# A change to a kernel

A Trainium2 kernel in raw Bass. Each change is traced through the code before it is run; then its result is given, and at the end why.

## The inputs

From the reference program:

~~~python
kernel_name = 'mk_perceiver_d4_seqx_r8_809cb6'
~~~

The reference program's inputs, by name, type and shape:

~~~text
x: float32 [2, 128, 256]
ctx_2048: float32 [2, 2048, 256]
mask_BxS2_bk0: bool [2, 2048]
mask_BxSxS2_ff0: float32 [2, 128, 2048]
L0_attn_norm1_w: float32 [256]
L0_attn_wq: float32 [256, 128]
L0_attn_wk: float32 [256, 128]
L0_attn_wv: float32 [256, 256]
L0_attn_w_ig: float32 [256, 8]
L0_attn_b_ig: float32 [8]
L0_attn_w_fg: float32 [256, 8]
L0_attn_b_fg: float32 [8]
L0_attn_w_og: float32 [256, 256]
L0_attn_mh_w: float32 [256]
L0_attn_w_out: float32 [256, 256]
L0_attn_norm2_w: float32 [256]
L0_attn_w_gate: float32 [256, 1024]
L0_attn_w_up: float32 [256, 1024]
L0_attn_w_down: float32 [1024, 256]
L0_ffn_wg: float32 [16, 256]
L0_ffn_shared_w1: float32 [512, 256]
L0_ffn_shared_w3: float32 [512, 256]
L0_ffn_shared_w2: float32 [256, 512]
L0_ffn_expert_w1: float32 [16, 256, 256]
L0_ffn_expert_w3: float32 [16, 256, 256]
L0_ffn_expert_w2: float32 [16, 256, 256]
L1_attn_w_qkv: float32 [768, 256]
L1_attn_b_qkv: float32 [768]
L1_attn_w_out: float32 [256, 256]
L1_attn_b_out: float32 [256]
L1_ffn_weight: float32 [256, 256]
L1_ffn_bias: float32 [256]
L2_xattn_wq: float32 [256, 256]
L2_xattn_bq: float32 [256]
L2_xattn_wk: float32 [256, 256]
L2_xattn_bk: float32 [256]
L2_xattn_wv: float32 [256, 256]
L2_xattn_bv: float32 [256]
L2_xattn_wo: float32 [256, 256]
L2_xattn_bo: float32 [256]
L2_attn_Wq: float32 [256, 256]
L2_attn_Wk: float32 [256, 64]
L2_attn_Wv: float32 [256, 64]
L2_attn_Wo: float32 [256, 256]
L2_ffn_factors: float32 [8, 256, 256]
L2_ffn_bias: float32 [256]
L3_xattn_wq: float32 [256, 2048]
L3_xattn_wk: float32 [256, 512]
L3_xattn_wv: float32 [256, 512]
L3_xattn_wo: float32 [2048, 256]
L3_xattn_wk_ctx: float32 [256, 512]
L3_xattn_wv_ctx: float32 [256, 512]
L3_xattn_q_norm_w: float32 [128]
L3_xattn_k_norm_w: float32 [128]
L3_attn_Wq: float32 [256, 256]
L3_attn_bq: float32 [256]
L3_attn_Wk: float32 [256, 128]
L3_attn_bk: float32 [128]
L3_attn_Wv: float32 [256, 128]
L3_attn_bv: float32 [128]
L3_attn_Wo: float32 [256, 256]
L3_attn_bo: float32 [256]
L3_attn_lq1: float32 [8]
L3_attn_lk1: float32 [8]
L3_attn_lq2: float32 [8]
L3_attn_lk2: float32 [8]
L3_attn_g_subln: float32 [16]
L3_ffn_w_gating: float32 [2, 256, 1024]
L3_ffn_w_linear: float32 [1024, 256]
~~~

## The kernel

This version passes the check below. Parts that the changes do not touch are left out, as marked.

~~~python
from contextlib import ExitStack
import concourse.bass as bass
from concourse import mybir
F32 = mybir.dt.float32
BF16 = mybir.dt.bfloat16
U8 = mybir.dt.uint8
ALU = mybir.AluOpType
ACT = mybir.ActivationFunctionType
AX = mybir.AxisListType
P = 128
B = 2
D = 256
DC = D // P
TOK = B * P
M = 2048
MC = M // P
VH = 8 * 17
BIG = 1e30
# ... lines 19 to 27 left out
    def step(self, ins):
        self.k += 1
        ins.then_inc(self.sem, 1)
        self.eng.wait_ge(self.sem, self.value())
# ... lines 32 to 53 left out
        self.ap, self.at, o = ap, {}, 0
# ... lines 55 to 57 left out
    def __call__(self, name, chunks=None):
# ... lines 59 to 61 left out
class Core:
# ... lines 63 to 66 left out
        self.const = Cols(sb("const", width(CONST)), CONST)
# ... lines 68 to 73 left out
        self.vv = sb("vv", 4 * MC * VH)
        self.big = sb("big", 12288)
        self.prob = sb("prob", 2 * (M + P))
# ... lines 77 to 82 left out
        self.xT = sb("xT", B * D).rearrange("p (b c t) -> p b c t", b=B, c=DC)
        self.att = sb("att", B * D).rearrange("p (b d) -> p b d", b=B)
        self.attT = sb("attT", B * D).rearrange("p (b c t) -> p b c t", b=B, c=DC)
        self.qz = sb("qz", 8 * 256)
        self.st = sb("st", 128)
# ... lines 88 to 91 left out
        self.small = sb("small", 512)
        self.ident16 = sb("ident16", P, BF16)
        self.cw = sb("cw", B * BLOCKS_MOE)
        self.ps = ctx.enter_context(nc.psum_tensor("ps", [P, 8, 512], F32))
    def s(self, name):
        if name not in self.sems:
            self.sems[name] = self.ctx.enter_context(self.nc.semaphore(name))
        return self.sems[name]
    def bank(self, i, n=512, k=1):
        if k == 1:
            return self.ps[:, i, 0:n]
        return self.ps[:, i:i + k, :].rearrange("p a n -> p (a n)")[:, 0:n]
def bc(ap, axis, n):
    shape = list(ap.shape)
    shape.insert(axis, n)
    return ap.unsqueeze(axis).broadcast_to(shape)
# ... lines 108 to 115 left out
class Norm:
    @staticmethod
    def vector(k, dve, o, n):
        st = k.st[:, 0:16]
# ... lines 120 to 142 left out
def turn(k, pe, src, bank):
    for b in range(B):
        for c in range(DC):
            o = (b * DC + c) * P
            last = pe.transpose(k.ps[:, bank, o:o + P], src[:, b, c * P:c * P + P], k.const("ident"))
    return last
class Cross:
# ... lines 150 to 154 left out
        self.blocks, self.chunks = blocks, chunks
        self.nk = blocks[-1][1]
        self.turns = (chunks + 3) // 4
        self.query, self.keys, self.values, self.vw, self.scale = query, keys, values, vw, scale
        self.before_max, self.prepare, self.finish = before_max, prepare, finish
        self.prep_steps, self.finish_steps, self.max_steps = prep_steps, finish_steps, max_steps
    def s(self, what):
        return self.k.s(self.name + "_" + what)
    def loop(self, eng):
        return eng.Fori(0, self.groups)
    def prob(self, u):
        return self.k.prob[:, u % 2 * (M + P):u % 2 * (M + P) + self.nk]
    def tensor(self, pe):
        k = self.k
        if self.base == 0:
            pe.sem_inc(self.s("product"), 2)
        def body(g):
            pe.wait_ge(self.s("queries"), g + (self.base_groups + 1))
            for j in range(self.units + 1):
# ... lines 174 to 183 left out
                if j >= 1:
# ... lines 185 to 188 left out
                    for t in range(self.turns + 1):
                        if t < self.turns:
# ... lines 191 to 194 left out
                            last.then_inc(self.s("turned"), 1)
# ... lines 196 to 200 left out
                    last.then_inc(self.s("product"), 1)
        self.run(pe, body)
    def run(self, eng, body, order=None, per=0):
        self.now = 0
# ... lines 205 to 215 left out
    def scalar(self, act):
        k = self.k
        if self.base == 0:
            act.sem_inc(self.s("exp"), 1)
        def body(g):
            for j in range(self.units):
                u = g * self.units + (self.base + j)
                act.wait_ge(self.s("max"), u + 1)
                act.wait_ge(self.s("product"), u + 1)
                act.wait_ge(self.s("finished"), u + 1)
                act.activation(self.prob(j), k.bank(0, self.nk, 5), ACT.Exp, bias=k.st[:, 30 + j % 2:31 + j % 2],
                               scale=self.scale, accum_out=k.st[:, 32 + j % 2:33 + j % 2]).then_inc(self.s("exp"), 1)
        self.run(act, body)
    def vector(self, dve, o):
# ... lines 230 to 233 left out
        def body(g):
            if self.prepare is not None:
                self.prepare(dve, o, g)
                dve.sem_inc(self.s("queries"), 1)
            for j in range(self.units + 1):
                if j < self.units:
                    u = g * self.units + (self.base + j)
                    parts = [(0, 1024), (1024, self.nk)]
                    for h, (lo, hi) in enumerate(parts):
                        dve.wait_ge(self.s("scores"), u * 2 + h + 1)
# ... lines 244 to 247 left out
                if j >= 1:
                    v = g * self.units + (self.base + j - 1)
                    for t in range(self.turns):
                        dve.wait_ge(self.s("turned"), v * self.turns + t + 1)
                        lo, hi = 512 * t, min(512 * t + 512, self.nk)
                        dve.tensor_copy(k.probT[:, lo:hi], k.ps[:, 5 + t % 2, 0:hi - lo]).then_inc(self.s("probT"), 1)
                    dve.wait_ge(self.s("exp"), v + 2)
                    i = (j - 1) % 2
                    o.step(dve.reciprocal(k.st[:, 34 + i:35 + i], k.st[:, 32 + i:33 + i]))
                    dve.wait_ge(self.s("product"), v + 3)
                    self.finish(dve, o, g, j - 1, k.ps[:, 7, 0:self.vw], k.st[:, 34 + i:35 + i]).then_inc(self.s("finished"), 1)
# ... lines 259 to 268 left out
        o.step(dve.tensor_tensor_reduce(out=s, in0=s, in1=mask(g, j, lo, hi), scale=1.0, scalar=-3e38,
                                        op0=ALU.add, op1=ALU.max, accum_out=out))
    return before_max
def layer0_cross(k):
    bias = k.big[:, 0:B * M].rearrange("p (b m) -> p b m", b=B)
    kt = k.kt.rearrange("p (b c m) -> p b c m", b=B, c=DC)
    vv = k.vv.rearrange("p (b c m h n) -> p b c m h n", b=B, c=DC, m=MC, h=8)
# ... lines 276 to 279 left out
    cross = Cross(
        k, "c", 1, B, [(i * 512, i * 512 + 512) for i in range(4)], MC,
        query=None, keys=lambda g, j, c, lo, hi: kt[:, j, c, lo:hi],
        values=lambda g, j, ch: vv[:, j, :, ch, :, 0:16], vw=D, scale=D ** -0.5,
# ... lines 284 to 289 left out
        last = pe.matmul(out, xT[:, b, c], w[:, c, 0:n], start=(c == 0), stop=(c == DC - 1))
# ... lines 291 to 293 left out
        last = pe.matmul(out, w[:, c, lo:lo + P], xT[:, :, c, :], start=(c == 0), stop=(c == DC - 1))
# ... lines 295 to 349 left out
    def add(self, dve, n, r, weight=None):
# ... lines 351 to 395 left out
class Mlstm:
    H, DK, DV = 8, 16, 32
    @staticmethod
    def vector(k, dve, o):
# ... lines 400 to 414 left out
        qz = k.qz.rearrange("p (h t) -> p h t", h=8)
        dve.tensor_tensor(qz, bc(k.ps[:, 0, 0:TOK], 1, 8), bc(k.const("heads16"), 2, TOK), ALU.mult).then_inc(s("m_q"), 1)
# ... lines 417 to 429 left out
        mx = k.small[:, 80:88]
# ... lines 431 to 435 left out
        for b in range(B):
# ... lines 437 to 453 left out
            dve.tensor_copy(k.probT[:, 0:1024], k.bank(1, 1024, 2)).then_inc(s("m_ctc"), 1)
# ... lines 455 to 479 left out
    def gpsimd(k, pool, o):
        s = k.s
        for n in range(3):
            pool.wait_ge(s("sum_squares"), n + 1)
            if n == 1:
                rsqrt_pool(k, pool, o, k.small[:, 120:136], k.small[:, 104:120], 1 / 32, 1e-6, 16).then_inc(s("sum_roots"), 1)
            else:
                rsqrt_pool(k, pool, o, k.st[:, 38:40], k.st[:, 36:38], 1 / D, 1e-6, 2).then_inc(s("sum_roots"), 1)
    @staticmethod
    def scalar(k, act, o):
        s = k.s
        for n in range(3):
            if n == 1:
                act.wait_ge(s("m_proj"), 1)
                act.copy(k.attT.rearrange("p b c t -> p (b c t)")[:, 0:TOK], k.ps[:, 3, 0:256]).then_inc(s("m_copied"), 1)
                act.wait_ge(s("m_proj"), 2)
                act.copy(k.hT[:, 0:512], k.ps[:, 1, :]).then_inc(s("m_copied"), 1)
                act.wait_ge(s("m_proj"), 3)
                act.activation(k.sg[:, 0:512], k.ps[:, 2, :], ACT.Exp, scale=-1.0).then_inc(s("m_copied"), 1)
# ... lines 499 to 502 left out
                act.activation(e, g[:, :, 8:16], ACT.Exp, scale=-15.0).then_inc(s("m_expf"), 1)
                act.wait_ge(s("m_1e"), 1)
                act.activation(e, e, ACT.Ln).then_inc(s("m_l"), 1)
                for b in range(B):
                    act.wait_ge(s("m_dm"), b + 1)
                    act.activation(k.big[:, 1024:2048], k.big[:, 1024:2048], ACT.Exp)
                    act.activation(k.small[:, 88:96], k.small[:, 88:96], ACT.Exp).then_inc(s("m_smat"), 1)
            act.wait_ge(s("m_turned"), n + 1)
            act.copy(k.xT.rearrange("p b c t -> p (b c t)"), k.bank(7)).then_inc(s("m_xT"), 1)
    @staticmethod
    def tensor(k, pe):
        s, w = k.s, k.w0
        def turned(n):
            pe.wait_ge(s("m_hin"), n + 1)
            turn(k, pe, k.att, 7).then_inc(s("m_turned"), 1)
# ... lines 518 to 521 left out
        project_T(k, pe, k.ps[:, 3, 0:256], k.xT, w("wk", DC), 0).then_inc(s("m_proj"), 1)
# ... lines 523 to 530 left out
        qz = k.qz.rearrange("p (h t) -> p h t", h=8)
        kT = k.attT.rearrange("p b c t -> p (b c t)")
        pe.wait_ge(s("m_l"), 1)
        pe.matmul(k.ps[:, 5, 32:48], k.const("upto"), k.small[:, 32:48], start=True, stop=True).then_inc(s("m_nf"), 1)
# ... lines 535 to 566 left out
class Router:
    @staticmethod
    def tensor(k, pe, n):
        pe.wait_ge(k.s("xT"), turned_norms(n))
# ... lines 571 to 605 left out
    def scalar(k, act):
        act.wait_ge(k.s("logits_less_max"), 1)
        act.activation(k.small[:, 288:320], k.small[:, 288:320], ACT.Exp).then_inc(k.s("router_exp"), 1)
# ... lines 609 to 611 left out
class Dense:
    @staticmethod
    def tensor(k, pe):
        s, w = k.s, k.w1
        pe.wait_ge(s("w12_in"), 32)
        pe.wait_ge(s("xT"), turned_norms(4))
# ... lines 618 to 641 left out
        turn(k, pe, k.att, 7).then_inc(s("att_turned"), 1)
# ... lines 643 to 647 left out
    def scalar(k, act):
# ... lines 649 to 651 left out
        for a in range(2):
            for c in range(2):
                i = a * 2 + c
                last = act.activation(k.qz[:, i * TOK:(i + 1) * TOK], k.ps[:, a, c * TOK:(c + 1) * TOK], ACT.Identity,
                                      bias=w("b_qk")[:, i:i + 1])
        last.then_inc(s("d_qk_sb"), 1)
        act.wait_ge(s("d_less"), 1)
        act.activation(k.sg[:, 0:TOK], k.sg[:, 0:TOK], ACT.Exp, scale=D ** -0.5).then_inc(s("d_p"), 1)
        act.wait_ge(s("att_turned"), 1)
        act.copy(flat(k.attT), k.bank(7)).then_inc(s("attT"), 1)
    @staticmethod
    def vector(k, dve, o):
# ... lines 664 to 673 left out
        dve.tensor_tensor(p, sc, bc(m, 2, P), ALU.subtract).then_inc(s("d_less"), 1)
# ... lines 675 to 683 left out
class Quant:
# ... lines 685 to 705 left out
    def weights_tensor(k, pe):
# ... lines 707 to 715 left out
        pe.matmul(k.ps[:, 5, 0:256], k.const("ones"), k.probT[:, 512:768], start=True, stop=True).then_inc(s("quant_t"), 1)
    @staticmethod
    def weights_scalar(k, act):
# ... lines 719 to 721 left out
        act.copy(flat(k.qwrow), k.bank(4, 768, 2)).then_inc(s("quant_ready"), 1)
# ... lines 723 to 734 left out
        o.step(dve.tensor_reduce(sx, src, AX.X, ALU.max, apply_absolute_value=True))
# ... lines 736 to 751 left out
    def gpsimd(k, pool, o):
        pool.wait_ge(k.s("sum_squares"), 4)
        rsqrt_pool(k, pool, o, k.st[:, 38:40], k.st[:, 36:38], 1 / D, 1e-8, 2).then_inc(k.s("sum_roots"), 1)
    @staticmethod
    def tensor(k, pe, n):
        s = k.s
        pe.wait_ge(s("quant_x"), n + 1)
        turn(k, pe, k.att, 7).then_inc(s("quant_turned"), 1)
# ... lines 760 to 766 left out
    def scalar(k, act, n):
        act.wait_ge(k.s("quant_turned"), n + 1)
        act.copy(flat(k.xq), k.bank(7)).then_inc(k.s("quant_xq"), 1)
class Context2:
# ... lines 771 to 805 left out
    def scalar(self, act):
# ... lines 807 to 810 left out
        with act.Fori(0, 4) as i:
            for b in range(B):
                act.wait_ge(s("p2_k"), i * 2 + (b + 1))
                for o in range(2):
                    last = act.activation(k.kt[:, bass.ds(i * 512 + (b * 2 + o) * M, 512)], k.ps[:, 4 * b + o, :], ACT.Identity,
                                          bias=k.w2("bk")[:, o:o + 1])
                last.then_inc(s("p2_k_sb"), 1)
    def vector(self, dve, o):
# ... lines 819 to 821 left out
        vv = k.vv.rearrange("p (b c m h n) -> p b c m h n", b=B, c=DC, m=MC, h=8)
# ... lines 823 to 836 left out
class Heads:
# ... lines 838 to 842 left out
    def s(self, what):
        return self.k.s("heads_" + what)
    def tensor(self, pe, values):
        k = self.k
        qz = k.qz.rearrange("p (s h t) -> p s h t", s=2, h=8)
        n = len(self.units)
        def scores(i):
            half, _, b, _ = self.units[i]
            pe.wait_ge(self.s("qz"), self.base + i + 1)
# ... lines 852 to 856 left out
            last.then_inc(self.s("scores"), 1)
        def turned(j):
            pe.wait_ge(self.s("exp"), self.base + j + 1)
# ... lines 860 to 864 left out
            last.then_inc(self.s("turned"), 1)
        def product(j):
            _, _, b, vcol = self.units[j]
            pe.wait_ge(self.s("probT"), self.base + j + 1)
            if j >= 1:
                pe.wait_ge(self.s("out"), self.base + j)
            for h in range(8):
                last = pe.matmul(k.ps[:, 6, h * self.dv:(h + 1) * self.dv], k.probT[:, h * P:(h + 1) * P],
                                 values(b, vcol(h)), start=True, stop=True)
            last.then_inc(self.s("product"), 1)
# ... lines 875 to 882 left out
    def scalar(self, act):
        k = self.k
        for i in range(len(self.units)):
            e = k.prob[:, i % 2 * 1024:(i % 2 + 1) * 1024]
            act.wait_ge(self.s("masked"), self.base + i + 1)
            act.activation(e, e, ACT.Exp).then_inc(self.s("exp"), 1)
    def vector(self, dve, o, out):
        k = self.k
        qz = k.qz.rearrange("p (s h t) -> p s h t", s=2, h=8)
        m = k.small[:, 340:348]
        n = len(self.units)
        def queries(i):
            half, head, b, _ = self.units[i]
            if i >= 2:
                dve.wait_ge(self.s("scores"), self.base + i - 1)
            dve.tensor_tensor(qz[:, i % 2], bc(self.q[:, half, b * P:(b + 1) * P], 1, 8), bc(self.heads[:, head:head + 8], 2, P),
                              ALU.mult).then_inc(self.s("qz"), 1)
        queries(0)
        queries(1)
        for i in range(n + 2):
            if i < n:
                if i >= 2:
                    dve.wait_ge(self.s("turned"), self.base + i - 1)
                e = k.prob[:, i % 2 * 1024:(i % 2 + 1) * 1024].rearrange("p (h t) -> p h t", h=8)
                dve.wait_ge(self.s("scores"), self.base + i + 1)
                o.step(dve.tensor_tensor(e, k.bank(2 * (i % 2), 1024, 2).rearrange("p (h t) -> p h t", h=8), bc(k.const("neg"), 1, 8), ALU.add))
                o.step(dve.tensor_reduce(m, e, AX.X, ALU.max))
                dve.tensor_tensor(e, e, bc(m, 2, P), ALU.subtract).then_inc(self.s("masked"), 1)
            if i >= 2:
                j = i - 2
                d = k.small[:, 348 + j % 2 * 8:356 + j % 2 * 8]
                dve.wait_ge(self.s("product"), self.base + j + 1)
                dve.tensor_tensor(out(j).rearrange("p (h d) -> p h d", h=8), k.ps[:, 6, 0:8 * self.dv].rearrange("p (h d) -> p h d", h=8),
                                  bc(d, 2, self.dv), ALU.mult).then_inc(self.s("out"), 1)
            if 1 <= i <= n:
                j = i - 1
                d = k.small[:, 348 + j % 2 * 8:356 + j % 2 * 8]
                dve.wait_ge(self.s("turned"), self.base + j + 1)
                dve.tensor_copy(k.probT[:, 0:1024], k.bank(4, 1024, 2)).then_inc(self.s("probT"), 1)
# ... lines 922 to 924 left out
            if i + 2 < n:
                queries(i + 2)
class Grouped:
    def __init__(self, k):
        self.k = k
        units = [(half, 0, b, lambda h, half=half: (half * 8 + h) // 4 * 16) for b in range(B) for half in range(2)]
        self.heads = Heads(k, k.const("heads16"), units, 16, 0)
        self.v = k.prob[:, 3072:3200].rearrange("p (b n) -> p b n", b=B)
    def tensor(self, pe):
        k, s, w = self.k, self.k.s, self.k.w2
        pe.wait_ge(s("xT"), turned_norms(7))
        for a, name in enumerate(("Wq", "Wk")):
            for c in range(2):
                last = project_T(k, pe, k.ps[:, a, c * TOK:(c + 1) * TOK], k.xT, w(name, DC), c * P)
            last.then_inc(s("g2_proj"), 1)
        for b in range(B):
            last = project(k, pe, k.ps[:, 2, b * 64:(b + 1) * 64], k.xT, b, w("Wv", DC), 64)
# ... lines 942 to 945 left out
        turn(k, pe, k.att, 7).then_inc(s("att_turned"), 1)
# ... lines 947 to 950 left out
    def scalar(self, act):
        k, s = self.k, self.k.s
        act.wait_ge(s("g2_proj"), 1)
        act.copy(flat(self.heads.q), k.bank(0)).then_inc(s("g2_q"), 1)
        act.wait_ge(s("g2_proj"), 2)
        act.copy(flat(self.heads.kk), k.bank(1))
        act.wait_ge(s("g2_proj"), 3)
        act.copy(flat(self.v), k.bank(2, 128)).then_inc(s("g2_sb"), 1)
        self.heads.scalar(act)
        act.wait_ge(s("att_turned"), 2)
        act.copy(flat(k.attT), k.bank(7)).then_inc(s("attT"), 1)
# ... lines 962 to 969 left out
class Split:
    def __init__(self, k, scratch):
        self.k, self.scratch = k, scratch
        self.parts = [[v[:, 768 * i:768 * i + 768].bitcast(BF16).rearrange("p (a m) -> p a m", a=3) for i in range(2)] for v in (k.qz, k.probT)]
        self.rest = [v[:, 1536:2048] for v in (k.qz, k.probT)]
# ... lines 975 to 981 left out
    def block(self, eng, o, layer, who, n):
        k, s = self.k, self.k.s
        i, b, c = self.shares[layer][who][n]
        before = n + (len(self.shares[0][who]) if layer else 0)
# ... lines 986 to 992 left out
        o.step(eng.tensor_tensor(rest, key, part[:, 0], ALU.subtract))
        o.step(eng.tensor_copy(part[:, 1], rest))
        o.step(eng.tensor_tensor(part[:, 2], rest, part[:, 1], ALU.subtract))
        return self.where(layer, who, n)
    def where(self, layer, who, n):
        i, b, c = self.shares[layer][who][n]
        before = n + (len(self.shares[0][who]) if layer else 0)
        return self.scratch[layer, b * DC + c].rearrange("a p m -> p a m")[:, :, i * 512:i * 512 + 512], self.parts[who][before % 2]
    def gpsimd(self, pool, o, layer):
        for n in range(len(self.shares[layer][1])):
            to, part = self.block(pool, o, layer, 1, n)
            pool.dma_start(to, part).then_inc(self.k.s("split_out1"), 16)
    def vector(self, dve, o, layer, n):
        self.block(dve, o, layer, 0, n)
        dve.sem_inc(self.k.s("split_ready"), 1)
    def store(self, queue, layer, n):
        queue.wait_ge(self.k.s("split_ready"), n + 1 + (len(self.shares[0][0]) if layer else 0))
        to, part = self.where(layer, 0, n)
        queue.dma_start(to, part).then_inc(self.k.s("split_out0"), 16)
# ... lines 1012 to 1018 stand in the diff
        self.rows = k.kt[:, 0:4096].bitcast(BF16).rearrange("p (s m) -> p s m", s=4)
# ... lines 1020 to 1026 stand in the diff
        return self.k.s("a_" + what)
    def at(self, what, count):
        return self.s(what), self.before.get(what, 0) + count
    def load_keys(self, sp, u):
        src = self.scratch[self.layer, u // 8]
        h = u % 8 * 16
        slot = self.rows[:, u % 4]
        for lo, parts in ((0, 3), (48, 2), (80, 1)):
            sp.dma_start(slot[lo:lo + 16 * parts, :], src[0:parts, h:h + 16, :].rearrange("a d m -> d a m")).then_inc(self.s(f"rows{u % 4}"), 16)
    def values(self, u, ch):
        lo = (u // 8 * MC + ch) * VH + u % 8 * 17
        return self.k.vv[:, lo:lo + 17]
    def split_queries(self, dve, o, source):
        for slot in range(2):
            dve.wait_ge(self.k.s(f"split_out{slot}"), Split.done(self.layer, slot))
        t0 = self.k.prob
        q, rest = t0[:, 0:512], t0[:, 512:1024]
        hi, mid, lo = (t0[:, 1024 + 256 * i:1280 + 256 * i].bitcast(BF16) for i in range(3))
        o.step(dve.tensor_scalar(q, flat(source), 0.25, None, ALU.mult))
        o.step(dve.tensor_copy(hi, q))
        o.step(dve.tensor_tensor(rest, q, hi, ALU.subtract))
        o.step(dve.tensor_copy(mid, rest))
        o.step(dve.tensor_tensor(lo, rest, mid, ALU.subtract))
        st = self.queries[:, 0:32 * P].rearrange("p (u n) -> p u n", n=P)
        for part, lo_, n in ((hi, 0, 3), (mid, 48, 2), (lo, 80, 1)):
            o.step(dve.tensor_copy(st[:, :, lo_:lo_ + 16 * n].rearrange("p u (d a) -> p u d a", a=n),
                                   bc(part.rearrange("p (u d) -> p u d", d=16), 3, n)))
# ... lines 1054 to 1065 stand in the diff
        for i in range(4):
            last = pe.matmul(k.ps[:, 7, P + 17 * i:P + 17 * i + 17], self.ot[:, i], self.sum4, start=True, stop=True)
        last.then_inc(self.s("gathered"), 1)
    def copy_product(self, act, u):
        act.wait_ge(*self.at("product", u + 1))
        if u >= 4:
            act.wait_ge(*self.at("gathered", u // 4))
# ... lines 1073 to 1097 stand in the diff
        two_ones = 1.0 + 0x3F80 / 2 ** 23
        o.step(pool.memset(k.kt[96:99, 0:4096], two_ones))
        pool.sem_inc(self.s("masks"), 1)
    def sync(self, sp, later):
        k = self.k
        for slot in range(2):
            sp.wait_ge(k.s(f"split_out{slot}"), Split.done(0, slot))
        for u in range(32):
            if u >= 4:
                sp.wait_ge(*self.at("keys_queries", 2 * (u - 3)))
            self.load_keys(sp, u)
            if u == 7:
                for to, source, loaded in later:
                    sp.dma_start(to, source).then_inc(k.s(loaded), 16)
    def tensor(self, pe):
        k, s = self.k, self.s
# ... lines 1114 to 1220 stand in the diff
        self.mask = mask
        self.turned = k.qz[:, 0:P].bitcast(BF16).rearrange("p (s t) -> p s t", s=2)
        self.p = [k.prob[:, 0:M], k.prob[:, M:2 * M], k.kt[:, 4096:4096 + M], k.kt[:, 4096 + M:4096 + 2 * M]]
        self.pT = k.big[:, 4096:8192].rearrange("p (s m) -> p s m", s=2)
        self.mx, self.nm = k.st[:, 48:52].rearrange("p (s h) -> p s h", s=2), k.st[:, 52:54]
    def sync(self, sp, later):
        k = self.k
        for slot in range(2):
            sp.wait_ge(k.s(f"split_out{slot}"), Split.done(1, slot))
        for u in range(32):
            if u >= 4:
                sp.wait_ge(*self.at("scores", 2 * (u - 3)))
            self.load_keys(sp, u)
            if u == 7:
                for to, source, loaded in later:
                    sp.dma_start(to, source).then_inc(k.s(loaded), 16)
    def tensor(self, pe):
        k, s = self.k, self.s
        def turn_next(u):
            pe.matmul(k.ps[0:96, 6, 0:P], self.queries[:, u * P:u * P + 96], k.ident16, start=True, stop=True).then_inc(s("turned"), 1)
        def scores(u, h):
            if u >= 1:
                pe.wait_ge(*self.at("reduced", 2 * u + h - 1))
            for n in (2 * h, 2 * h + 1):
                last = pe.matmul(k.ps[:, n, :], self.turned[0:96, u % 2], self.rows[0:96, u % 4, n * 512:(n + 1) * 512], start=True, stop=True)
            last.then_inc(s("scores"), 1)
        def turn_prob(u, n):
            if 4 * u + n >= 2:
                pe.wait_ge(*self.at(f"copied{n % 2}", 2 * u + n // 2))
            for ch in range(4):
                last = pe.transpose(k.ps[:, 4 + n % 2, ch * P:(ch + 1) * P], self.p[u % 4][:, (4 * n + ch) * P:(4 * n + ch + 1) * P], k.const("ident"))
            last.then_inc(s("prob_turned"), 1)
        pe.wait_ge(*self.at("queries", 1))
        turn_next(0)
        for t in range(35):
            if t < 32:
                pe.wait_ge(*self.at("turned_sb", t + 1))
                pe.wait_ge(*self.at(f"rows{t % 4}", 48 * (t // 4 + 1)))
                scores(t, 0)
            if 2 <= t < 34:
                pe.wait_ge(*self.at("exp", 2 * (t - 2) + 2))
                turn_prob(t - 2, 0)
                turn_prob(t - 2, 1)
            if t < 32:
                scores(t, 1)
            if t < 31:
                turn_next(t + 1)
            if t >= 3:
                u = t - 3
                for half in range(2):
                    pe.wait_ge(*self.at(f"copied{half}", 2 * u + 2))
                if u >= 1:
# ... lines 1273 to 1280 stand in the diff
            if t >= 3 and t % 4 == 2:
                self.gather(pe, (t - 6) // 4)
    def copy_prob(self, copy, eng, u, n):
        eng.wait_ge(*self.at("prob_turned", 4 * u + n + 1))
        if u >= 2:
            eng.wait_ge(*self.at("product", u - 1))
        copy(self.pT[:, u % 2, 512 * n:512 * n + 512], self.k.ps[:, 4 + n % 2, :]).then_inc(self.s(f"copied{n % 2}"), 1)
    def scalar(self, act):
        k, s = self.k, self.s
        def turned(u):
            act.wait_ge(*self.at("turned", u + 1))
            if u >= 2:
                act.wait_ge(*self.at("scores", 2 * u - 2))
            act.copy(self.turned[0:96, u % 2], k.ps[0:96, 6, 0:P]).then_inc(s("turned_sb"), 1)
        def exp(u, h):
            e = self.p[u % 4][:, h * 1024:(h + 1) * 1024]
            act.activation(e, e, ACT.Exp, bias=self.nm[:, u % 2:u % 2 + 1]).then_inc(s("exp"), 1)
        turned(0)
        for t in range(35):
            if 1 <= t < 33:
                act.wait_ge(*self.at("shift", t))
                exp(t - 1, 0)
            if 2 <= t < 34:
                self.copy_prob(act.copy, act, t - 2, 0)
            if t < 31:
                turned(t + 1)
            if 1 <= t < 33:
                exp(t - 1, 1)
            if t >= 3:
                self.copy_product(act, t - 3)
            if 2 <= t < 34:
                self.copy_prob(act.copy, act, t - 2, 2)
    def vector(self, dve, o):
        k, s = self.k, self.s
        self.split_queries(dve, o, k.att)
        dve.sem_inc(s("queries"), 1)
        def masked(u, h):
            dve.wait_ge(*self.at("scores", 2 * u + h + 1))
            if u >= 4 and h == 0:
                dve.wait_ge(*self.at("prob_turned", 4 * (u - 3)))
            dve.tensor_tensor_reduce(out=self.p[u % 4][:, h * 1024:(h + 1) * 1024], in0=k.bank(2 * h, 1024, 2),
                                     in1=self.mask[:, u // 16, h * 1024:(h + 1) * 1024], scale=1.0, scalar=-3e38,
                                     op0=ALU.add, op1=ALU.max, accum_out=self.mx[:, u % 2, h:h + 1]).then_inc(s("reduced"), 1)
        for t in range(35):
            if t < 32:
                if t >= 2:
                    dve.wait_ge(*self.at("shift", t - 1))
# ... lines 1328 to 1330 left out
            if t < 32:
                masked(t, 1)
                dve.wait_ge(*self.at("reduced", 2 * t + 2))
                if t >= 2:
                    dve.wait_ge(*self.at("exp", 2 * (t - 2) + 2))
                dve.tensor_reduce(self.nm[:, t % 2:t % 2 + 1], self.mx[:, t % 2], AX.X, ALU.max, negate=True).then_inc(s("shift"), 1)
            if 2 <= t < 34:
                self.copy_prob(dve.tensor_copy, dve, t - 2, 3)
            if t >= 6 and t % 4 == 2:
                self.normalize(dve, o, (t - 6) // 4)
QH, KVH, DH = 16, 4, 128
class Wide:
    def __init__(self, k):
# ... lines 1344 to 1353 left out
        self.heads = k.prob[:, 0:20 * DH]
        self.turned = w2[:, 0:20 * DH]
        self.ssq = k.small[:, 380:400]
        self.rs = k.small[:, 400:420]
        self.cross = [self.make(b) for b in range(B)]
    def make(self, b):
        k = self.k
        def prepare(dve, o, g):
            o.step(dve.tensor_copy(self.qs, k.qz[:, bass.ds(g * 512, 512)]))
        def keys(g, j, c, lo, hi):
            return k.kt[:, bass.ds(g * M + lo, hi - lo)] if lo < M else self.ks[:, bass.ds(g * P, P)]
        def values(g, j, ch):
            return k.vv[:, bass.ds(g * M + ch * P, P)] if ch < MC else self.vs[:, bass.ds(g * P, P)]
        def before_max(dve, o, g, j, lo, hi, out):
# ... lines 1368 to 1390 left out
    def context_tensor(self, pe, b):
        k, s = self.k, self.k.s
        wk, wv = self.kv("wk_ctx", DC), self.kv("wv_ctx", DC)
        with pe.Fori(0, 2) as i:
            for slot in range(2):
# ... lines 1396 to 1402 left out
                def squares(h):
                    pe.wait_ge(s("p3_sq"), n * 4 + (h + 1))
                    pe.matmul(k.ps[:, 2 + h % 2, :], k.const("ones"), self.sq[:, h % 2], start=True, stop=True).then_inc(s("p3_ss"), 1)
# ... lines 1406 to 1417 left out
    def context_scalar(self, act, b):
# ... lines 1419 to 1423 left out
        with act.Fori(0, 2) as i:
            o.enter(i, 4)
            for slot in range(2):
                for h in (0, 2):
                    e = i * 8 + (4 * (4 * b + slot) + h)
                    for hh in (h, h + 1):
                        act.wait_ge(s("p3_k"), e + (hh - h + 1))
                        act.copy(k.kt[:, bass.ds(i * 1024 + (hh * M + slot * 512), 512)], k.ps[:, hh % 2, :]).then_inc(s("p3_raw"), 1)
                    act.wait_ge(s("p3_ss"), e + 2)
                    o.step(act.activation(flat(self.r), k.bank(2, 1024, 2), ACT.Ln, scale=1.0 / DH, bias=k.st[:, 44:45]))
                    act.activation(flat(self.r), flat(self.r), ACT.Exp, scale=-0.5).then_inc(s("p3_r"), 2)
        o.leave(2)
    def context_vector(self, dve, b):
# ... lines 1437 to 1440 left out
        vv = k.vv[:, 0:KVH * M].rearrange("p (h m) -> p h m", h=KVH)
# ... lines 1442 to 1463 left out
    def tensor(self, pe, b):
        k, s = self.k, self.k.s
        if b == 0:
            pe.wait_ge(s("xT"), turned_norms(9))
# ... lines 1468 to 1472 left out
        project(k, pe, k.ps[:, 5, :], k.xT, b, self.kv("wv", DC), 512).then_inc(s("h3_products"), 1)
# ... lines 1474 to 1492 left out
    def scalar(self, act, b, order):
# ... lines 1494 to 1497 left out
        act.copy(self.vs, k.ps[:, 5, :]).then_inc(s("h3_copied"), 1)
# ... lines 1499 to 1501 left out
        act.copy(self.ks, k.ps[:, 4, :]).then_inc(s("h3_copied"), 1)
        self.cross[b].scalar(act)
        act.wait_ge(s("h3_products"), 4 * b + 3)
        act.copy(k.qz, k.bank(0, 2048, 4)).then_inc(s("h3_copied"), 1)
    def vector(self, dve, o, b):
# ... lines 1507 to 1510 left out
        dve.tensor_reduce(self.ssq, t3, AX.X, ALU.add).then_inc(s("h3_ssq"), 1)
# ... lines 1512 to 1532 left out
class Differential:
# ... lines 1534 to 1544 left out
    def tensor(self, pe):
        k, s, w = self.k, self.k.s, self.k.w3
        pe.wait_ge(s("xT"), turned_norms(10))
# ... lines 1548 to 1558 left out
        turn(k, pe, k.att, 7).then_inc(s("att_turned"), 1)
# ... lines 1560 to 1563 left out
    def scalar(self, act):
        k, s, w = self.k, self.k.s, self.k.w3
        act.wait_ge(s("e3_lam"), 1)
        act.activation(k.small[:, 364:366], k.small[:, 364:366], ACT.Exp).then_inc(s("e3_lam_exp"), 1)
        for a, (dst, bias) in enumerate(((self.heads.q, "bq"), (self.heads.kk, "bk"))):
# ... lines 1569 to 1574 left out
        act.copy(flat(k.attT), k.bank(7)).then_inc(s("attT"), 1)
    def vector(self, dve, o):
# ... lines 1577 to 1591 left out
        at = flat(k.att).rearrange("p (h d) -> p h d", d=16)
# ... lines 1593 to 1595 left out
        dve.tensor_reduce(k.small[:, 420:452], sq, AX.X, ALU.add).then_inc(s("sum_squares"), 1)
# ... lines 1597 to 1603 left out
    def gpsimd(self, pool, o):
        pool.wait_ge(self.k.s("sum_squares"), 5)
        rsqrt_pool(self.k, pool, o, self.k.small[:, 452:484], self.k.small[:, 420:452], 1 / 16, 1e-6, 32).then_inc(self.k.s("sum_roots"), 1)
I32 = mybir.dt.int32
EXPONENT = 0x7F800000
class Eight:
# ... lines 1610 to 1630 left out
    def weights_gpsimd(self, pool, o):
        s = self.k.s
        for i in range(3):
# ... lines 1634 to 1636 left out
            pool.tensor_tensor(self.w[:, c], self.raw[:, c], self.tmp[:, c], ALU.subtract).then_inc(s("e8_w"), 1)
    def vector(self, dve, o):
# ... lines 1639 to 1642 left out
        dve.tensor_tensor(x, x, t, ALU.subtract).then_inc(s("quant_x"), 1)
        dve.wait_ge(s("e8_w"), 3)
        hf = self.h.rearrange("p i t -> p (i t)")
        for i in range(2):
# ... lines 1647 to 1655 left out
            dve.tensor_tensor(hf[:, c], a, t, ALU.subtract).then_inc(s("e8_h"), 1)
# ... lines 1657 to 1660 left out
    def scalar(self, act, o):
        k, s = self.k, self.k.s
        act.wait_ge(s("quant_turned"), 4)
        act.copy(flat(k.xq), k.bank(7)).then_inc(s("quant_xq"), 1)
# ... lines 1665 to 1669 left out
    def tensor(self, pe):
        k, s = self.k, self.k.s
        pe.wait_ge(s("quant_x"), 4)
        turn(k, pe, k.xn, 7).then_inc(s("quant_turned"), 1)
# ... lines 1674 to 1689 left out
def build(nc, dram, out):
    with ExitStack() as ctx:
# ... lines 1692 to 1708 left out
        def _(sp):
            sp.dma_start(k.x, dram["x"]).then_inc(s("x_const_in"), 16)
            sp.dma_start(k.const.ap[:, :], dram["const"]).then_inc(s("x_const_in"), 16)
            sp.dma_start(k.qz[:, 0:6 * D], dram["quant"]).then_inc(s("quant_in"), 16)
            sp.dma_start(k.mask8[:, :], dram["mask8"]).then_inc(s("mask8_in"), 16)
            for b in range(B):
                sp.dma_start(k.kt[:, b * 2 * M:(b + 1) * 2 * M], dram["ctxT"][b]).then_inc(s("context_in"), 16)
                sp.dma_start(k.vv[:, b * 32 * VH:(b + 1) * 32 * VH], dram["ctx"][b]).then_inc(s("context_in"), 16)
# ... lines 1717 to 1734 left out
        def _(pe):
# ... lines 1736 to 1739 left out
            pe.wait_ge(s("xT"), 1)
# ... lines 1741 to 1760 left out
            pe.wait_ge(s("xT"), turned_norms(8))
# ... lines 1762 to 1834 left out
        def _(dve):
# ... lines 1836 to 1841 left out
            bias = k.big[:, 0:B * M]
# ... lines 1843 to 1873 left out
            o.step(dve.tensor_tensor(k.x, k.x, bc(k.w1("bias"), 1, B), ALU.add))
# ... lines 1875 to 1905 left out
def rows(w):
# ... lines 1907 to 1979 left out
~~~

## The check

Each version is built for the chip and then run in the instruction-level simulator with its race detector on. The run must end, and the outputs must be finite and agree with the reference within bounds. A version can fail by a data race, a semaphore race, a deadlock, NaN or inf, wrong values, a read of memory that it has not written, or a refusal by the build. The simulator fills memory that was never written with NaN and refuses most reads of bytes that still belong to an earlier tile.

## Change 1, to the kernel above

~~~diff
--- before.py
+++ after.py
@@ -1012,7 +1012,7 @@
 class Keys:
     COLS = 17
     FIRST = {"rows0": 384, "rows1": 384, "rows2": 384, "rows3": 384, "queries": 1, "turned": 34, "turned_sb": 34, "scores": 128,
-             "reduced": 128, "shift": 32, "exp": 96, "product": 32, "ot": 32, "gathered": 8, "out": 8}
+             "reduced": 128, "shift": 32, "exp": 64, "product": 32, "ot": 32, "gathered": 8, "out": 8}
     def __init__(self, k, scratch, layer):
         self.k, self.scratch, self.layer = k, scratch, layer
         self.before = self.FIRST if layer else {}
@@ -1020,7 +1020,7 @@
         self.queries = k.probT[:, 0:33 * P // 2].bitcast(BF16)
         self.ot = flat(k.xn).rearrange("p (s t) -> p s t", s=4)
         xT = flat(k.xT)
-        self.neg_s, self.neg_t, self.neg_upto, self.ones_row = (xT[:, 64 * i:64 * i + 64].bitcast(BF16) for i in range(4))
+        self.neg_s, self.neg_t = (xT[:, 64 * i:64 * i + 64].bitcast(BF16) for i in range(2))
         self.sum4 = xT[:, 256:256 + self.COLS]
         self.inv = k.st[:, 56:60]
     def s(self, what):
@@ -1054,12 +1054,12 @@
         o.step(dve.memset(self.queries.rearrange("p (u n) -> p u n", n=P)[:, :, 96:99], 0.0))
         o.step(dve.memset(self.k.ps[:, 7, 0:P], 0.0))
         o.step(dve.tensor_reduce(self.sum4, self.k.const("ident").rearrange("p (j d) -> p d j", d=32)[:, 0:self.COLS], AX.X, ALU.add))
-    def product(self, pe, u, tiles):
-        k, n = self.k, len(tiles)
-        for i, (p, ch) in enumerate(tiles):
-            g = i % 4
-            last = pe.matmul(k.ps[32 * g:32 * g + 17, 7, 0:P], self.values(u, ch), p, start=(i < 4), stop=(i + 4 >= n))
-        last.then_inc(self.s("product"), 1)
+    def product(self, pe, u, chunks, pT):
+        for ch in chunks:
+            g = ch % 4 * 32
+            last = pe.matmul(self.k.ps[g:g + 17, 7, 0:P], self.values(u, ch), pT[:, ch * P:(ch + 1) * P], start=(ch < 4), stop=(ch + 4 >= MC))
+        if chunks[-1] == MC - 1:
+            last.then_inc(self.s("product"), 1)
     def gather(self, pe, g):
         k = self.k
         pe.wait_ge(*self.at("ot", 4 * g + 4))
@@ -1073,25 +1073,27 @@
         act.copy(self.ot[:, u % 4], self.k.ps[:, 7, 0:P]).then_inc(self.s("ot"), 1)
     def normalize(self, dve, o, g):
         k = self.k
-        y = k.ps[:, 7, P:P + 68].rearrange("p (u n) -> p u n", n=17)
         dve.wait_ge(*self.at("gathered", g + 1))
+        y = self.total(dve, o, g, k.ps[:, 7, P:P + 68].rearrange("p (u n) -> p u n", n=17))
         o.step(dve.reciprocal(self.inv, y[:, :, 16]))
         dve.tensor_tensor(flat(k.att)[:, 64 * g:64 * g + 64].rearrange("p (u d) -> p u d", d=16), y[:, :, 0:16],
                           bc(self.inv, 2, 16), ALU.mult).then_inc(self.s("out"), 1)
+    def total(self, dve, o, g, y):
+        return y
 class Causal(Keys):
     def __init__(self, k, scratch):
         super().__init__(k, scratch, 0)
         self.turned = k.qz[:, 0:256].bitcast(BF16).rearrange("p (s a t) -> p s a t", s=2, a=2)
-        self.pT = k.prob.rearrange("p (s m) -> p s m", s=2)
+        self.dropped = k.qz[:, 512:1056]
+        self.pT = k.prob[:, 0:4096].rearrange("p (s m) -> p s m", s=2)
         self.mx, self.nm, self.limit = k.st[:, 48:53], k.st[:, 53:54], k.st[:, 54:55]
+        self.weight = k.st[:, 60:68].rearrange("p (s u) -> p s u", s=2)
+        self.sums = k.small[:, 0:68]
     def gpsimd(self, pool, o):
         k = self.k
         pool.wait_ge(k.s("block_y"), 22)
         o.step(pool.tensor_copy(self.neg_s, k.const("neg")))
         o.step(pool.tensor_scalar(self.neg_t, k.const("drop_T"), -BIG, None, ALU.mult))
-        o.step(pool.tensor_scalar(self.neg_upto, k.const("upto"), -BIG, None, ALU.mult))
-        o.step(pool.memset(self.ones_row, 0.0))
-        o.step(pool.memset(self.ones_row[96:99, :], 1.0))
         o.step(pool.memset(self.limit, -1e4))
         for slot in range(2):
             pool.wait_ge(k.s(f"split_out{slot}"), Split.done(0, slot))
@@ -1114,107 +1116,138 @@
         def turn_next(u):
             return pe.matmul(k.ps[0:99, 6, P:2 * P], self.queries[:, u * P:u * P + 99], k.ident16, start=True, stop=True)
         def turn_max(u):
+            pe.wait_ge(*self.at("shift", u + 1))
             return pe.matmul(k.ps[0:99, 6, 0:P], self.queries[:, u * P:u * P + 99], k.ident16, start=True, stop=True)
+        def turn(t):
+            if t >= 1:
+                last = turn_max(t - 1)
+            if t < 31:
+                last = turn_next(t + 1)
+            last.then_inc(s("turned"), 1)
         def scores(u, n):
             if 4 * u + n >= 2:
                 pe.wait_ge(*self.at("reduced", 4 * u + n - 1))
-            q = self.turned[0:96, u % 2, 1]
             b = k.ps[:, n % 2, :]
-            last = pe.matmul(b, q, self.rows[0:96, u % 4, n * 512:(n + 1) * 512], start=True, stop=(n < 3))
+            last = pe.matmul(b, self.turned[0:96, u % 2, 1], self.rows[0:96, u % 4, n * 512:(n + 1) * 512], start=True, stop=(n < 3))
             if n == 3:
                 last = pe.matmul(b[:, 384:512], k.ident16, self.neg_s, start=False, stop=True)
             last.then_inc(s("scores"), 1)
         def keys_queries(u, h):
+            if u >= 1:
+                pe.wait_ge(*self.at("exp", 2 * u + h - 1))
             q = self.turned[0:99, u % 2, 0]
             r = self.rows[0:99, u % 4]
             for ch in range(8 * h, 8 * h + 8):
                 out = k.ps[:, 2 + ch // 4, ch % 4 * P:ch % 4 * P + P]
                 last = pe.matmul(out, r[:, ch * P:(ch + 1) * P], q, start=True, stop=(ch < 15))
             if h == 1:
-                pe.matmul(out, k.ident16, self.neg_t, start=False, stop=True)
-                limit = k.ps[:, 6, 2 * P:3 * P]
-                pe.matmul(limit, self.ones_row[0:99, :], q, start=True, stop=False)
-                last = pe.matmul(limit, k.ident16, self.neg_upto, start=False, stop=True)
+                last = pe.matmul(out, k.ident16, self.neg_t, start=False, stop=True)
             last.then_inc(s("keys_queries"), 1)
+        def product(u, h):
+            pe.wait_ge(*self.at("exp", 2 * u + h + 1))
+            if h == 0 and u >= 1:
+                pe.wait_ge(*self.at("ot", u))
+            if h == 0 and u >= 4 and u % 4 == 0:
+                pe.wait_ge(*self.at("out", u // 4))
+            self.product(pe, u, range(8 * h, 8 * h + 8), self.pT[:, u % 2])
         pe.wait_ge(*self.at("queries", 1))
         pe.wait_ge(*self.at("masks", 1))
+        for g in range(4):
+            lo = (g * MC + MC - 1) * VH
+            last = pe.matmul(k.ps[:, 4 + g // 2, g % 2 * VH:g % 2 * VH + VH], k.const("drop_T"), k.vv[:, lo:lo + VH], start=True, stop=True)
+        last.then_inc(s("masks"), 1)
         turn_next(0).then_inc(s("turned"), 1)
-        for t in range(34):
+        pe.wait_ge(*self.at("masks", 3))
+        for t in range(36):
+            now = t >= 7 and t % 4 == 3
+            if t < 33:
+                pe.wait_ge(*self.at("turned_sb", t + 1))
             if t < 32:
-                pe.wait_ge(*self.at("turned_sb", t + 1))
                 pe.wait_ge(*self.at(f"rows{t % 4}", 48 * (t // 4 + 1)))
                 scores(t, 0)
                 scores(t, 1)
+            if 2 <= t < 34:
+                keys_queries(t - 2, 0)
+            if now:
+                self.gather(pe, (t - 7) // 4)
             if t < 33:
-                if t == 32:
-                    pe.wait_ge(*self.at("turned_sb", 33))
-                if t >= 2:
-                    pe.wait_ge(*self.at("exp", 3 * (t - 1)))
-                if t >= 1:
-                    pe.wait_ge(*self.at("shift", t))
-                    last = turn_max(t - 1)
-                if t < 31:
-                    last = turn_next(t + 1)
-                last.then_inc(s("turned"), 1)
-            if t >= 2:
-                u = t - 2
-                pe.wait_ge(*self.at("exp", 3 * u + 3))
-                if u >= 1:
-                    pe.wait_ge(*self.at("ot", u))
-                if u >= 4 and u % 4 == 0:
-                    pe.wait_ge(*self.at("out", u // 4))
-                p = self.pT[:, u % 2]
-                self.product(pe, u, [(p[:, ch * P:(ch + 1) * P], min(ch, MC - 1)) for ch in range(MC + 1)])
+                turn(t)
             if t < 32:
                 scores(t, 2)
-            if 1 <= t < 33:
-                pe.wait_ge(*self.at("turned_sb", t + 2))
-                keys_queries(t - 1, 0)
+            if 3 <= t < 35 and not now:
+                product(t - 3, 0)
             if t < 32:
                 scores(t, 3)
-            if 1 <= t < 33:
-                keys_queries(t - 1, 1)
-            if t >= 2 and t % 4 == 1:
-                self.gather(pe, (t - 5) // 4)
+            if 3 <= t < 35 and now:
+                product(t - 3, 0)
+            if 2 <= t < 34:
+                if t == 33:
+                    pe.wait_ge(*self.at("turned_sb", 34))
+                keys_queries(t - 2, 1)
+            if 3 <= t < 35:
+                product(t - 3, 1)
     def scalar(self, act):
         k, s = self.k, self.s
         bank = k.ps[:, 6, 0:2 * P].rearrange("p (a t) -> p a t", a=2)
+        act.wait_ge(*self.at("masks", 2))
+        act.copy(self.dropped.rearrange("p (a n) -> p a n", a=2), k.ps[:, 4:6, 0:2 * VH]).then_inc(s("masks"), 1)
         act.wait_ge(*self.at("turned", 1))
         act.copy(self.turned[0:99, 0, 1], bank[0:99, 1]).then_inc(s("turned_sb"), 1)
-        for t in range(34):
+        def exp(u, h):
+            if h == 0 and u >= 2:
+                act.wait_ge(*self.at("product", u - 1))
+            act.wait_ge(*self.at("keys_queries", 2 * u + h + 1))
+            act.activation(self.pT[:, u % 2, h * 1024:(h + 1) * 1024], k.bank(2 + 2 * h, 1024, 2), ACT.Exp).then_inc(s("exp"), 1)
+        for t in range(35):
+            if 2 <= t < 34:
+                exp(t - 2, 0)
             if t < 33:
                 lo, hi = (1 if t == 0 else 0), (1 if t >= 31 else 2)
                 act.wait_ge(*self.at("turned", t + 2))
                 act.copy(self.turned[0:99, (t + 1) % 2, lo:hi], bank[0:99, lo:hi]).then_inc(s("turned_sb"), 1)
-            if t >= 2:
-                self.copy_product(act, t - 2)
-            if 1 <= t < 33:
-                u = t - 1
-                p = self.pT[:, u % 2]
-                if u >= 2:
-                    act.wait_ge(*self.at("product", u - 1))
-                for h in range(2):
-                    act.wait_ge(*self.at("keys_queries", 2 * u + h + 1))
-                    act.activation(p[:, h * 1024:(h + 1) * 1024], k.bank(2 + 2 * h, 1024, 2), ACT.Exp).then_inc(s("exp"), 1)
-                act.activation(p[:, 2048:2176], k.ps[:, 6, 2 * P:3 * P], ACT.Exp, bias=self.limit).then_inc(s("exp"), 1)
+            if 2 <= t < 34:
+                exp(t - 2, 1)
+            if t >= 3:
+                self.copy_product(act, t - 3)
+            if t >= 5 and t % 4 == 1:
+                g = (t - 5) // 4
+                act.wait_ge(*self.at("log_weight", g + 1))
+                w = self.weight[:, g % 2]
+                act.activation(w, w, ACT.Exp, bias=self.limit).then_inc(s("weight"), 1)
     def vector(self, dve, o):
         k, s = self.k, self.s
         o.step(dve.tensor_scalar(self.mx[:, 4:5], k.const("neg")[:, P - 1:P], -1.0, -BIG, ALU.mult, ALU.add))
         o.step(dve.tensor_tensor(self.mx[:, 4:5], self.mx[:, 4:5], k.const("neg1e4")[:, P - 1:P], ALU.add))
         self.split_queries(dve, o, k.xn)
         dve.sem_inc(s("queries"), 1)
-        for t in range(32):
-            for n in range(4):
-                dve.wait_ge(*self.at("scores", 4 * t + n + 1))
-                dve.tensor_reduce(self.mx[:, n:n + 1], k.ps[:, n % 2, :], AX.X, ALU.max).then_inc(s("reduced"), 1)
-            dve.wait_ge(*self.at("reduced", 4 * t + 4))
-            o.step(dve.tensor_reduce(self.nm, self.mx, AX.X, ALU.max, negate=True))
-            c = [self.queries[:, t * P + 96 + i:t * P + 97 + i] for i in range(2)]
-            o.step(dve.tensor_copy(c[0], self.nm))
-            dve.tensor_tensor(c[1], self.nm, c[0], ALU.subtract).then_inc(s("shift"), 1)
-            if t >= 5 and t % 4 == 1:
-                self.normalize(dve, o, (t - 5) // 4)
-        self.normalize(dve, o, 7)
+        shifts = self.queries.rearrange("p (u n) -> p u n", n=P)
+        def larger(u, n):
+            dve.wait_ge(*self.at("scores", 4 * u + n + 1))
+            dve.tensor_reduce(self.mx[:, n:n + 1], k.ps[:, n % 2, :], AX.X, ALU.max).then_inc(s("reduced"), 1)
+        for t in range(36):
+            if t < 32:
+                larger(t, 0)
+                larger(t, 1)
+            if t >= 7 and t % 4 == 3:
+                self.normalize(dve, o, (t - 7) // 4)
+            if t < 32:
+                larger(t, 2)
+                larger(t, 3)
+                dve.wait_ge(*self.at("reduced", 4 * t + 4))
+                o.step(dve.tensor_reduce(self.nm, self.mx, AX.X, ALU.max, negate=True))
+                o.step(dve.tensor_copy(shifts[:, t, 96:97], self.nm))
+                dve.tensor_tensor(shifts[:, t, 97:98], self.nm, shifts[:, t, 96:97], ALU.subtract).then_inc(s("shift"), 1)
+                if t % 4 == 3:
+                    dve.wait_ge(*self.at("shift", t + 1))
+                    last = shifts[:, t - 3:t + 1, 96:98]
+                    dve.scalar_tensor_tensor(self.weight[:, t // 4 % 2], last[:, :, 0], 1e4, last[:, :, 1], ALU.min, ALU.add
+                                             ).then_inc(s("log_weight"), 1)
+    def total(self, dve, o, g, y):
+        t = self.sums.rearrange("p (u n) -> p u n", n=17)
+        dve.wait_ge(*self.at("weight", g + 1))
+        o.step(dve.tensor_tensor(t, self.dropped[:, 68 * g:68 * g + 68].rearrange("p (u n) -> p u n", n=17), bc(self.weight[:, g % 2], 2, 17), ALU.mult))
+        o.step(dve.tensor_tensor(t, t, y, ALU.add))
+        return t
 class Masked(Keys):
     def __init__(self, k, scratch, mask):
         super().__init__(k, scratch, 1)
@@ -1273,8 +1306,7 @@
                     pe.wait_ge(*self.at("ot", u))
                 if u >= 4 and u % 4 == 0:
                     pe.wait_ge(*self.at("out", u // 4))
-                p = self.pT[:, u % 2]
-                self.product(pe, u, [(p[:, ch * P:(ch + 1) * P], ch) for ch in range(MC)])
+                self.product(pe, u, range(MC), self.pT[:, u % 2])
             if 2 <= t < 34:
                 turn_prob(t - 2, 2)
                 turn_prob(t - 2, 3)
~~~

### Trace

1. The hunks in order.
   - `FIRST["exp"]` goes from 96 to 64.
   - `neg_upto` and `ones_row` are removed from `xT`.
   - `Keys.product` takes chunks and increments only after chunk 15.
   - `normalize` calls `total`.
   - `Causal.__init__` adds `dropped` (`qz` 512:1056), `weight` (`st` 60:68) and `sums` (`small` 0:68), and cuts `pT` to 4096 columns.
   - `gpsimd` loses three mask writes.
   - `tensor` adds four `drop_T` matmuls (banks 4, 5) and `turn(t)`; `keys_queries` and `product` now lag two and three trips.
   - `scalar` adds the copy to `dropped`, splits `exp` in two and adds `weight`.
   - `vector` moves `normalize` and adds `log_weight` and `total`.
   - `Masked` calls the new `product`.

2. Counts carried to layer 1. `exp` is incremented twice per unit, 64. `turned` is 1 plus `turn(0)` to `turn(32)`, 34. `turned_sb` is 1 plus 33, 34. `product` increments once per unit, at `chunks[-1] == MC - 1`, 32. All match `FIRST`.

3. Is `masks` ambiguous? The pool makes 1. The PE waits for 1 and its last `drop_T` matmul makes 2. ACT waits for 2 and makes 3. The PE waits for 3. Each increment follows the previous one, so the chain is strict.

4. `dropped`: `lo = (g * MC + MC - 1) * VH` is chunk 15 of group g, 136 columns. Two fit in 272 columns of bank 4 and two in bank 5. Unit u lands at 17u, so `68 * g` covers units 4g to 4g+3. The second `start=True` in a bank clears only bits, not data, by the Trainium skill's PSUM page, and nothing accumulates there. In `qz`, 512:1056 overlaps Split's parts. The pool waits for `split_out{slot}` before `masks` 1, so those DMAs have read their bytes. `turned` ends at column 256.

5. Is the weight arithmetic equal to the old extra tile? The old tile had exp(shift − 1e4) on keys not excluded by `upto`, times chunk 15. The new form has `drop_T` transposed times chunk 15, scaled by exp(min(hi, 1e4) + lo − 1e4) per query. For nm = 1e4 split as 9984 + 16 the exponent is 0. The min keeps a large nm finite. `limit` is written by the pool before `masks` 1.

6. `weight` slots: DVE writes slot m%2 at t = 4m+3, after `wait_ge(shift, t + 1)`. ACT exponentiates it at t = 4m+5 after `log_weight` m+1. `total` reads it at t = 4m+7 after `weight` m+1, and does so before DVE's next write to that slot at 4m+11. That closes.

7. Does the PE/ACT/DVE loop block? Trip t = 7: `keys_queries(5, 0)` waits for `exp` 9, which is `exp(4, 0)` on ACT trip 6. `gather(0)` waits for `ot` 4, copied on ACT trip 6. `turn(7)` waits for `shift` 7, made on DVE trip 6. DVE's `normalize(0)` needs `gathered` 1 and `weight` 1 (ACT trip 5). `scores(7, 2)` needs only `reduced` 29. `product(4, 0)` waits for `out` 1, which DVE issues before `larger(7, 2)`. ACT's `exp(5, 0)` needs `product` 4, from PE trip 6. No cycle appears. The last gather and normalize are both at t = 35, inside `range(36)`.

8. Bank 7: `product(u, 0)` waits for `ot` u, so the previous copy has finished. At u = 4, 8, … it also waits for `out`, so DVE's read of columns 128:196 is over. Gathers come before that product and after `ot` 4g+4. Banks 2 to 5: `keys_queries(u, h)` waits for `exp` 2u+h, written as `2 * u + h - 1` plus the helper's missing one, and that deserves its count.

9. Correction of step 8: the line is `self.at("exp", 2 * u + h - 1)`, and `exp(v, h)` makes the count 2v+h+1. With v = u−1 that is 2u+h−1, exactly the previous unit's read of the same half. The constant is right; the "2u+h" of step 8 was wrong. `exp` waits for `product` u−1, i.e. unit u−2, before writing `pT[:, u % 2]`.

10. The `turned` buffer, a middle trip. ACT trip t copies to `self.turned[0:99, (t + 1) % 2, lo:hi]`: half 0 is unit t−1 with its maximum, half 1 is unit t+1. It makes `turned_sb` t+2. So unit u's half 0 is ready at `turned_sb` u+3. At PE trip t, `keys_queries(t - 2, 0)` reads unit t−2, needing `turned_sb` t+1. The top of the trip supplies it: `if t < 33: pe.wait_ge(*self.at("turned_sb", t + 1))`. Trips 2 to 32 are covered.

11. The last trip, t = 33. Is unit 31 covered? `keys_queries(31, 0)` needs `turned_sb` 34, made by ACT trip 32 (lo, hi = 0, 1, slot 33 % 2 = 1). The top wait is skipped because 33 < 33 is false. The line `if t == 33: pe.wait_ge(*self.at("turned_sb", 34))` stands before `keys_queries(t - 2, 1)`, after the half-0 call. So `keys_queries(31, 0)` reads `self.turned[0:99, 1, 0]` before that wait.

12. Does another wait order it? `keys_queries(31, 0)` waits for `exp` 61, which is `exp(30, 0)`. ACT trip 32 issues `exp(t - 2, 0)` first and only then waits for `turned` 34 and copies. So `exp` 61 precedes the copy and orders nothing after it. On PE trip 32, `product(29, 0)` waits for `exp` 59 and `ot` 29, `keys_queries(30, 1)` for `exp` 60, and `product(29, 1)` for `exp` 60. None reaches past ACT's copy. No gather falls on t = 33 (33 % 4 = 1), and the scores and row waits are limited to t < 32. The Trainium skill's overview says the engines run in parallel and synchronise only through semaphores, so ACT's write of `turned` slot 1, half 0, and the PE's read of it as the moving operand are unordered.

13. Remaining places: `sums` and `inv` are used by DVE alone with steps between dependent operations. Rows reload after `keys_queries` 2(u−3), made on PE trip u−2, before trip u needs them. Whether omitted code uses `small` 0:68 or `st` 60:68 cannot be seen.

14. Weighing: the counts, banks and waits close, except for the last trip of `keys_queries(…, 0)`. If the PE gets ahead it would use unit 29's stale half 0 and give wrong values for unit 31. The missing order exists on every schedule, and a race detector reports it before any comparison of outputs. Forecast: a data race between ACT's copy into `turned` and the PE's matmul at t = 33.

Verdict before the run: it fails with a data race (chance of passing: 4 in 100).

### Result

The version failed with a data race.

~~~text
RaceCondition: Single-core race (core 0)
READ(qz) without proper synchronization with prior op WRITE(qz) which is Activation instruction #178, but this READ is only synchronized with Activation instructions through #177.
Prior Instruction I-6355 : ACT TensorCopy wait:S[a_turned]>=34 out=[dt.bfloat16@qz_set+256:[[4096, 99], [1, 128]]] in=[dt.float32@ps_set+3072:[[4096, 99], [1, 128]]]  update:S[a_turned_sb]++1
Current Instruction I-2501 :  PE Matmult wait:S[a_exp]>=61 out=[dt.float32@ps_set+1024:[[4096, 128], [1, 128]]] in=[dt.bfloat16@qz_set+256:[[4096, 99], [1, 128]], dt.bfloat16@kt_set+6144:[[16384, 99], [1, 128]]] start_tensor_calc=True stop_tensor_calc=True tile_size=(128, 128) tile_position=(0, 0) 
~~~

## Trying a fix

Steps 11 and 12 found it: I-2501, waiting only for `a_exp` 61, reads `qz_set+256` (slot 1, half 0), which I-6355 writes before `a_turned_sb` 34. That wait must precede `keys_queries(31, 0)`; extending the top-of-trip wait covers both halves, making the late one redundant.

~~~diff
--- before.py
+++ after.py
@@ -1161,5 +1161,5 @@
         for t in range(36):
             now = t >= 7 and t % 4 == 3
-            if t < 33:
+            if t < 34:
                 pe.wait_ge(*self.at("turned_sb", t + 1))
             if t < 32:
@@ -1182,6 +1182,4 @@
                 product(t - 3, 0)
             if 2 <= t < 34:
-                if t == 33:
-                    pe.wait_ge(*self.at("turned_sb", 34))
                 keys_queries(t - 2, 1)
             if 3 <= t < 35:
~~~

At t = 33 the PE now waits for `turned_sb` 34 before either half. ACT makes it on trip 32 after `turned` 34, which the PE's own `turn(32)` has already supplied, so no cycle arises and every count stays. The remaining risk is a second fault hidden until now in the last trips or in layer 1, where left-out code may use `small` 0:68 or `st` 60:68; the printed waits there close. Chance of passing: 88 in 100.

The patched version passed the check.

The run confirms that `if t < 34:` cures the fault in the simulator; the patched version was not run on a chip. No order beyond the need is added: only `keys_queries(31, 0)` and `product(30, 0)` stand between the new wait and the deleted one, and the first needs it. Nothing of the change is given up. The forecast's doubt over left-out uses of `small` and `st` did not show as a fault.

## Why change 1 failed

The deciding rule, from the code, is that a count made before a write orders nothing about that write: ACT's `exp(30, 0)` increments before its copy. Before the change, `keys_queries(t - 1, 0)` was protected by the wait for `turned_sb` t+2 that stood immediately before it.

A chip is exposed too: the Trainium skill's architecture page says that engines run in parallel and synchronise only through semaphores. The PE could read unit 29's half 0.

The trace in hindsight. Steps 10 to 12 decided it, and the run of the patched version bears them out.

Step 8 is false where it says "`keys_queries(u, h)` waits for `exp` 2u+h"; the line gives 2u+h−1, which step 9 put right. `turned` 34, `reduced` 29 at trip 7 and the 9984 + 16 split recount correctly. Step 5 is too broad where it says "The min keeps a large nm finite": `ALU.min` caps only the first part of the shift, and the second part is added uncapped.

The patched version shares the printed lines behind steps 2 to 9, and its run reported no fault from them. Step 13 left uses of `small` and `st` in left-out lines open; the run reported no fault from them.

To carry over. When the lag of a software-pipelined loop changes, check the guard of each wait on the first and last trips, and check that the wait stands before the first reader, not only before a later one.
